# A change to a kernel

A Trainium2 kernel in raw Bass. Each change is traced through the code before it is run; then its result is given, and at the end why.

## The inputs

From the reference program:

~~~python
kernel_name = 'mk_decoder_postln_d1_seqx_r4_370b8a'
~~~

The reference program's inputs, by name, type and shape:

~~~text
x: float32 [2, 512, 1024]
ctx_4096: float32 [2, 1024, 1024]
L0_attn_w_q: float32 [1024, 4096]
L0_attn_w_k: float32 [1024, 1024]
L0_attn_w_v: float32 [1024, 1024]
L0_attn_w_o: float32 [4096, 1024]
L0_attn_w_lq: float32 [1024, 256]
L0_attn_w_lk: float32 [256, 4096]
L0_attn_w_lv: float32 [1024, 4096]
L0_attn_w_lo: float32 [4096, 1024]
L0_xattn_x1_scale: float32 [1]
L0_xattn_x1_zp: float32 [1]
L0_xattn_x2_scale: float32 [1]
L0_xattn_x2_zp: float32 [1]
L0_ffn_weight: float32 [1024, 1024]
~~~

## The kernel

This version passes the check below. Parts that the changes do not touch are left out, as marked.

~~~python
from contextlib import ExitStack
import numpy as np
import concourse.bass as bass
from concourse import mybir
ALU = mybir.AluOpType
ACT = mybir.ActivationFunctionType
F32 = mybir.dt.float32
F32R = mybir.dt.float32r
BF16 = mybir.dt.bfloat16
RMAX = bass.bass_isa.ReduceOp.max
P = 128
B, S, D = 2, 512, 1024
H, KVH, HD = 32, 8, 128
HG = H // KVH
LAT = 256
SC = 1024
FFN = 1024
KT = D // P
TT = S // P
N = 512
EPS = 1e-5
THETA = 10000.0
SCALE = 1.0 / float(np.sqrt(HD))
# ... lines 24 to 41 left out
UNITS = 8
ROPES = 2 * HG + 1
TRI = [(3, 0, 0, 512), (2, 1, 512, 384), (0, 2, 896, 128), (1, 2, 1024, 256)]
PAIR_AT = 256
# ... lines 46 to 51 stand in the diff
def distances(slots):
    last, out = {}, []
    for n, p in enumerate(positions()):
        s = slots[p]
        out.append(n - last[s] if s in last else 0)
        last[s] = n
    return out
def nth_use():
    count, out = {}, []
    for p in positions():
        s = RAW_SLOT[p]
        count[s] = count.get(s, 0) + 1
        out.append(count[s])
# ... lines 65 to 75 stand in the diff
    return b * PER_BATCH + C_LQ + g * CHUNKS + c
def program(nc, wstream, xt, x, ctxt, wf, cos, sin, mask, ident, quant, out):
    ctx = ExitStack()
    with ctx:
        def sem(name):
            return ctx.enter_context(nc.semaphore(name))
        r_dram = nc.dram_tensor("r_scratch", (2, P, TT, N), F32, kind="Internal").ap()
        q2_dram = nc.dram_tensor("q2_scratch", (2 * B * KT, P, N), BF16, kind="Internal").ap()
# ... lines 84 to 86 left out
        def sb(name, shape, dt, stack=ctx):
            return stack.enter_context(nc.sbuf_tensor(name, shape, dt))
        cos_sb, sin_sb, mask_sb = (sb(n, [P, S], F32) for n in ("cos_sb", "sin_sb", "mask_sb"))
# ... lines 90 to 95 stand in the diff
        row_abs = sb("row_abs", [P, NT], F32)
        qv = sb("qv", [P, 4], F32)
        sc = sb("sc", [P, 28], F32)
        q1_sums, q1_shift = sb("q1_sums", [P, NT], F32), sb("q1_shift", [P, NT], F32)
        stage = sb("stage", [P, N], F32)
        stage_q = sb("stage_q", [P, N], BF16)
        col_part = sb("col_part", [P, 2, N], F32)
        stage_w, piece_hi = sb("stage_w", [P, N], F32), sb("piece_hi", [P, N], F32R)
        with ExitStack() as mem:
            xT_hi, xT_lo = (sb(n, [P, KT, S], F32R, mem) for n in ("xT_hi", "xT_lo"))
            lq_hi, lq_lo = (sb(n, [P, 2, S], F32R, mem) for n in ("lq_hi", "lq_lo"))
            v_hi, v_lo = (sb(n, [P, TT, HD], F32R, mem) for n in ("v_hi", "v_lo"))
# ... lines 108 to 110 left out
            probs = sb("probs", [P, 2, SPW], F32, mem)
            pT_hi, pT_lo = (sb(n, [P, SPW], F32R, mem) for n in ("pT_hi", "pT_lo"))
            acc = sb("acc", [P, TT, D], F32, mem)
            o_hi, o_lo = (sb(n, [P, UNITS, S], F32R, mem) for n in ("o_hi", "o_lo"))
            w_raw = sb("w_raw", [P, RAW, N], F32, mem)
            w_hi, w_lo = (sb(n, [P, SPLIT, N], F32R, mem) for n in ("w_hi", "w_lo"))
            q1T = sb("q1T", [P, TT, D], BF16, mem)
        def at(kb, name, shape, dt):
            with ExitStack() as mem:
                if kb:
                    sb(f"ahead_of_{name}", [P, 256 * kb], F32, mem)
                return sb(name, shape, dt, mem)
# ... lines 123 to 128 stand in the diff
        x2T_lo = [at(96, "x2T_lo0", [P, TT, D], F32R), at(148, "x2T_lo1", [P, TT, D], F32R)]
        parked_0, parked = at(112, "parked_0", [P, D], F32), at(80, "parked", [P, TT - 1, D], F32)
        q2 = at(164, "q2", [P, KT, D], BF16)
        q1f, q1 = at(180, "q1f", [P, 2, D], F32), at(188, "q1", [P, 2, D], BF16)
        q1T_1 = at(192, "q1T_1", [P, 2, D], BF16)
        corr1 = at(196, "corr1", [P, D], F32)
        x_first = at(132, "x_first", [P, KT, S], F32)
# ... lines 136 to 148 left out
        BANK_A = [ctx.enter_context(nc.psum_tensor(f"bank_a{i}", [P, N], F32)) for i in range(4)]
        BANK_B = [ctx.enter_context(nc.psum_tensor(f"bank_b{i}", [P, N], F32)) for i in range(4)]
# ... lines 151 to 173 left out
        scores_ready = sem("scores_ready")
        scores_seen = sem("scores_seen")
        masked = sem("masked")
        exped = sem("exped")
        inverted = sem("inverted")
        normed = sem("normed")
# ... lines 180 to 185 stand in the diff
        ln_root, ln_inv, ln_done = sem("ln_root"), sem("ln_inv"), sem("ln_done")
        qv_in = sem("qv_in")
# ... lines 188 to 232 left out
        block = ctx.enter_context(nc.Block())
        @block.sync
        def _(sp):
            def load(b, g, c, pos, n):
# ... lines 237 to 242 left out
                row = chunk(0, g, c)
# ... lines 244 to 337 left out
            for half in range(2):
                part = slice(N * half, N * (half + 1))
# ... lines 340 to 343 left out
        def _(pool):
            def low(b, g, c, pos):
# ... lines 346 to 397 left out
        def _(act):
            def high(b, g, c, pos, n):
                r, s = RAW_SLOT[pos], SPLIT_SLOT[pos]
                if unused(g, c):
                    if c == C_PREV:
                        act.wait_ge(hi_done, chunk(b, g, c))
                        act.sem_inc(hi_done, C_OWN - C_PREV)
# ... lines 405 to 409 left out
                nc.scalar.activation(w_hi[:, s], w_raw[:, r], ACT.Copy).then_inc(hi_done, 1)
# ... lines 411 to 420 left out
            def split_x(b, quarter):
# ... lines 422 to 429 left out
                nc.scalar.activation(xT_hi[:, 2 * quarter:2 * quarter + 2].rearrange("p k n -> p (k n)"),
                                     x_raw[quarter % 2], ACT.Copy).then_inc(x_hi_done, 1)
            def first_high(k):
                act.wait_ge(x_first_in[k], 16)
                nc.scalar.activation(xT_hi[:, k], x_first[:, k], ACT.Copy).then_inc(first_hi_done, 1)
# ... lines 435 to 453 stand in the diff
                act.wait_ge(scalars, 1)
                nc.scalar.activation(spread[:, n:n + 1], moments[:, n, 1:2], ACT.Sqrt,
                                     bias=col(EPS_AT)).then_inc(ln_root, 1)
            def shift_piece(G, j):
                act.wait_ge(stage_in, 16 * (2 * G + j + 1))
                act.wait_ge(scalars, 1)
                nc.scalar.activation(stage[:], stage[:], ACT.Identity, bias=qv[:, 3:4],
                                     scale=col(IS2)).then_inc(affine, 1)
            def piece_high(m):
                act.wait_ge(w_clipped, m + 1)
                wait(act, wf_out, 32 * m)
                nc.scalar.activation(piece_hi[:], stage_w[:], ACT.Copy).then_inc(piece_hi_done, 1)
            def shift_x1(i):
                to = q1f_0 if i < TT else q1f
# ... lines 468 to 472 left out
                nc.scalar.activation(to[:, i % 2], acc[:, i % TT], ACT.Relu, bias=qv[:, 1:2],
                                     scale=col(IS1)).then_inc(q1_shifted, 1)
            def centre_q1(i):
                of = q1f_0 if i < TT else q1f
                to = q1_0[:, i] if i < TT else q1[:, i % 2]
# ... lines 478 to 480 left out
                nc.scalar.activation(to, of[:, i % 2], ACT.Identity, bias=col(NRZ1),
                                     accum_out=q1_sums[:, i:i + 1]).then_inc(q1_done, 1)
            def add_sums(i):
                act.wait_ge(q1_done, i + 1)
                nc.scalar.activation(q1_shift[:, i:i + 1], q1_sums[:, i:i + 1], ACT.Copy,
                                     scale=col(C3)).then_inc(sums_scaled, 1)
                act.wait_ge(sums_scaled, i + 1)
                nc.scalar.activation(acc[:, i % TT], acc[:, i % TT], ACT.Identity,
                                     bias=q1_shift[:, i:i + 1]).then_inc(sums_added, 1)
            def copy_q1T(i):
                act.wait_ge(q1T_ready, i + 1)
                bank = BANK_A[i] if i < TT else BANK_B[i % 2]
                to = q1T[:, i] if i < TT else q1T_1[:, i % 2]
                if i >= TT + 2:
                    act.wait_ge(cross_ready, 2 * TT + 2 * (i - TT - 1))
                nc.scalar.activation(to, bank[:].bitcast(BF16), ACT.Copy).then_inc(q1T_done, 1)
            def load_q2_0():
                act.wait_ge(chunk_used, PER_BATCH)
                act.wait_ge(q2_out, 16 * 2 * KVH)
                for h in range(2):
                    of = q2_dram[0:2 * KT].rearrange("(k h) p n -> h p k n", h=2)
                    act.dma_start(q2_0[h][:], of[h]).then_inc(q2_0_in[h], 16)
# ... lines 503 to 505 left out
            def load_acc(h):
                act.wait_ge(r_out, 16 * (h + 1))
                of = x[1].rearrange("p (t n) -> p t n", t=TT)
                act.dma_start(acc[:, :, N * h:N * (h + 1)], of[:, :, N * h:N * (h + 1)]).then_inc(acc_in, 16)
# ... lines 510 to 525 left out
                    load_acc((28, 30).index(c))
                if c in (26, 28):
                    store_r((26, 28).index(c))
# ... lines 529 to 534 stand in the diff
                        bank = BANK_A if late else BANK_B
                        nc.scalar.activation(lv_hi[:, t], bank[t][:], ACT.Copy).then_inc(lv_hi_done, 1)
                for c in range(CHUNKS):
                    if late and 13 <= c < 16:
# ... lines 539 to 549 stand in the diff
                        act.wait_ge(chunk_used, chunk(b, g, C_Q))
                        nc.scalar.activation(v_raw, BANK_B[1][:], ACT.Copy).then_inc(v_copied, 1)
                    if c == 7:
                        rotated_high(G, 4, keys_hi[:, 0])
                    if c == 9:
                        act.wait_ge(vT_ready, G + 1)
                        nc.scalar.activation(v_hi[:].rearrange("p t n -> p (t n)"), BANK_B[2][:],
                                             ACT.Copy).then_inc(v_hi_done, 1)
                    if c in (8, 19):
                        shift_piece(G, (8, 19).index(c))
                    if b and not tg and c < C_PREV:
# ... lines 561 to 563 left out
                    if c == C_PREV:
                        if not late:
                            latent_values_high()
# ... lines 567 to 588 stand in the diff
                        load_first(act, k)
                    for c in range(C_LQ):
                        first_high(2 * c)
# ... lines 592 to 598 left out
                for l in range(2):
                    act.wait_ge(*((chunk_used, chunk(b, 0, 0)) if l else (lq_ready, b + 1)))
                    nc.scalar.activation(lq_hi[:, l], BANK_B[l][:], ACT.Copy).then_inc(lq_hi_done, 1)
                for c in range(2, AHEAD):
                    high(b, 0, c, c, (0, chunk(b, 0, c)))
# ... lines 604 to 610 stand in the diff
                        if c in (0, 2, 4, 6):
                            split_x(b + 1, c // 2)
            def root(i, n):
                act.wait_ge(moments_ready, n + 1)
                nc.scalar.activation(spread[:, i:i + 1], moments[:, i, 1:2], ACT.Sqrt,
                                     bias=col(EPS_AT)).then_inc(roots_ready, 1)
            def apply_layernorm(i):
# ... lines 618 to 620 left out
                nc.scalar.activation(tile(i), tile(i), ACT.Identity, bias=shift[:, i:i + 1],
                                     scale=spread[:, i:i + 1]).then_inc(x2_done, 1)
            def x2T_high(i):
                for half in range(2):
                    act.wait_ge(x2T_ready, 2 * i + half + 1)
                    nc.scalar.activation(x2T_hi[i // TT][:, i % TT, N * half:N * (half + 1)],
                                         BANK_B[2 * (i % 2) + half][:], ACT.Copy).then_inc(x2T_hi_done, 1)
            def park(t):
                act.wait_ge(ffn_ready, 2 * t + 2)
                for half in range(2):
                    nc.scalar.activation(product_of(t)[:, N * half:N * (half + 1)],
                                         BANK_A[2 * (t % 2) + half][:], ACT.Copy).then_inc(ffn_parked, 1)
# ... lines 633 to 688 left out
        def _(dve):
            def rotate(G, i, bank, ready):
# ... lines 691 to 694 left out
                nc.vector.tensor_tensor(a, bank[:], cos_sb[:], ALU.mult)
                nc.vector.tensor_tensor(r[0:64], bank[64:128], sin_sb[64:128], ALU.mult)
                nc.vector.tensor_tensor(r[64:128], bank[0:64], sin_sb[0:64], ALU.mult).then_inc(rope_read, 1)
                dve.wait_ge(rope_read, ROPES * G + i + 1)
                nc.vector.tensor_tensor(a, a, r, ALU.add).then_inc(rope_sum, 1)
# ... lines 700 to 714 stand in the diff
                dve.wait_ge(inverted, UNITS * G + u + 1)
                for i, (_, _, at, w) in enumerate(TRI):
# ... lines 717 to 731 stand in the diff
                for t in range(TT):
                    dve.wait_ge(*bank_done(part_ready, p, t, used))
# ... lines 734 to 736 left out
                    nc.vector.tensor_tensor(where, BANK_A[t][:], where, ALU.add).then_inc(added, 1)
            def quantise_piece(b, G, j):
# ... lines 739 to 744 left out
                nc.vector.tensor_scalar(stage_q[:], stage[:], ROUND, col(RZ2), ALU.add,
                                        ALU.subtract).then_inc(q2_done, 1)
# ... lines 747 to 760 left out
            def round_x1(i):
                at_i = (q1f_0 if i < TT else q1f)[:, i % 2]
                dve.wait_ge(q1_shifted, i + 1)
                nc.vector.tensor_scalar(at_i, at_i, QMAX, ROUND, ALU.min, ALU.add).then_inc(q1_rounded, 1)
            def cross_residual(t, half):
# ... lines 766 to 769 left out
                nc.vector.scalar_tensor_tensor(out=where, in0=BANK_A[t][:], scalar=col(S12), in1=where,
                                               op0=ALU.mult, op1=ALU.add).then_inc(cross_summed, 1)
# ... lines 772 to 783 left out
            def layernorm_of_x1(b, t):
# ... lines 785 to 788 left out
                nc.vector.tensor_scalar(acc[:, t], acc[:, t], moments[:, n, 0:1], spread[:, n:n + 1],
                                        ALU.subtract, ALU.mult).then_inc(ln_done, 1)
# ... lines 791 to 823 left out
            def group(b, g, first):
                G = g + KVH * b
                p = 4 * KVH * b + 4 * g - 2
                tiles = [(BANK_A[h], bank_done(lk_ready, G, h, chunk(b, g, C_KV)), keys_hi[:, 1 + h], keys_lo[:, 1 + h])
                         for h in range(HG)]
                tiles += [(BANK_B[0], (kv_ready, G + 1), keys_hi[:, 0], keys_lo[:, 0])]
                tiles += [(BANK_A[h], bank_done(q_ready, G, h, chunk(b, g, C_LV)), q_hi[:, h], q_lo[:, h]) for h in range(HG)]
                for i in range(ROPES):
# ... lines 832 to 838 stand in the diff
                        rotated_low(G, i, hi, lo)
                        if first and b == 0:
                            scalar_work()
                        dve.wait_ge(v_hi_done, G + 1)
                        nc.vector.tensor_tensor(v_lo[:].rearrange("p t n -> p (t n)"), BANK_B[2][:],
                                                v_hi[:].bitcast(F32).rearrange("p t n -> p (t n)"),
                                                ALU.subtract).then_inc(v_lo_done, 1)
# ... lines 846 to 860 left out
                def latent_values_low():
                    for t in range(TT):
                        dve.wait_ge(lv_hi_done, TT * G + t + 1)
                        bank = BANK_A if late else BANK_B
                        nc.vector.tensor_tensor(lv_lo[:, t], bank[t][:], lv_hi[:, t].bitcast(F32),
# ... lines 866 to 897 stand in the diff
                nc.vector.tensor_tensor(xT_lo[:, k].rearrange("p k n -> p (k n)"), x_raw[quarter % 2],
                                        xT_hi[:, k].bitcast(F32).rearrange("p k n -> p (k n)"),
                                        ALU.subtract).then_inc(x_lo_done, 1)
# ... lines 901 to 904 left out
            def correct(b, half):
                corr = corr1 if b else corr0
                dve.wait_ge(colsum_ready, 2 * b + half + 1)
                nc.vector.tensor_scalar(corr[:, N * half:N * (half + 1)], BANK_B[2 + half][:], col(C1), col(C2),
                                        ALU.mult, ALU.add).then_inc(corr_done, 1)
            def first_low(c):
                r, s = RAW_SLOT[LQ_POS + c], SPLIT_SLOT[LQ_POS + c]
                dve.wait_ge(hi_done, c + 1)
                nc.vector.tensor_tensor(w_lo[:, s], w_raw[:, r], w_hi[:, s].bitcast(F32),
                                        ALU.subtract).then_inc(lo_done, 1)
            for b in range(B):
                if b == 0:
                    for k in range(KT):
                        dve.wait_ge(first_hi_done, k + 1)
                        nc.vector.tensor_tensor(xT_lo[:, k], x_first[:, k], xT_hi[:, k].bitcast(F32),
                                                ALU.subtract).then_inc(first_lo_done, 1)
                        if k % 2:
                            first_low(k // 2)
                for l in range(2):
                    dve.wait_ge(lq_hi_done, 2 * b + l + 1)
                    nc.vector.tensor_tensor(lq_lo[:, l], BANK_B[l][:], lq_hi[:, l].bitcast(F32),
                                            ALU.subtract).then_inc(lq_lo_done, 1)
# ... lines 927 to 931 left out
                    layernorm_of_x1(0, 0)
                    layernorm_of_x1(0, 1)
# ... lines 934 to 940 stand in the diff
                    x_low(b + 1, 0)
                    x_low(b + 1, 1)
# ... lines 943 to 953 left out
            def layernorm(i, n, done):
                dve.wait_ge(roots_ready, n + 1)
                link(nc.vector.reciprocal(spread[:, i:i + 1], spread[:, i:i + 1]))
                nc.vector.tensor_scalar(tile(i), tile(i), moments[:, i, 0:1], spread[:, i:i + 1],
                                        ALU.subtract, ALU.mult).then_inc(done, 1)
# ... lines 959 to 967 left out
            def x2T_low(i):
                for half in range(2):
                    dve.wait_ge(x2T_hi_done, 2 * i + half + 1)
                    part = slice(N * half, N * (half + 1))
                    nc.vector.tensor_tensor(x2T_lo[i // TT][:, i % TT, part], BANK_B[2 * (i % 2) + half][:],
                                            x2T_hi[i // TT][:, i % TT, part].bitcast(F32),
                                            ALU.subtract).then_inc(x2T_lo_done, 1)
# ... lines 975 to 1066 left out
            for half in range(2):
                where = tile(i)[:, N * half:N * (half + 1)]
                nc.vector.tensor_scalar(where, where, moments[:, i, 0:1], spread[:, i:i + 1],
                                        ALU.subtract, ALU.mult).then_inc(y_done, 1)
        @block.tensor
        def _(pe):
            def product(dst, still, move, start, stop):
                nc.tensor.matmul(dst, still[0], move[0], start=start, stop=False)
                nc.tensor.matmul(dst, still[0], move[1], start=False, stop=False)
                return nc.tensor.matmul(dst, still[1], move[0], start=False, stop=stop)
# ... lines 1077 to 1081 left out
            def scores(G, u, first, late):
                h, latent = unit(u, first)
# ... lines 1084 to 1095 stand in the diff
                    if u == 0 and late:
                        pe.wait_ge(*((rope_read, ROPES * G + HG + 1), (v_copied, G + 1), (v_lo_done, G + 1))[bank])
                    elif u == 0:
                        pe.wait_ge(lv_lo_done, TT * G + bank + 1)
                    if qt:
                        keys = keys_hi[:, of, 0:w], keys_lo[:, of, 0:w]
                        to = BANK_B[bank][:, col:col + w]
                    elif first:
                        keys = keys_hi[:, of, 0:P], keys_lo[:, of, 0:P]
                        to = BANK_B[bank][:, PAIR_AT + P * (u % 2):PAIR_AT + P * (u % 2) + P]
                    else:
# ... lines 1107 to 1127 stand in the diff
                pe.wait_ge(pT_lo_done, 3 * (UNITS * G + u + 1))
                if u == (HG if late else 0):
                    pe.wait_ge(lv_lo_done, TT * G + TT)
                if u == 0:
# ... lines 1132 to 1144 stand in the diff
            def output(b, g, c, pos, i, p, base, free):
                half, u = i // 4, i % 4
                split(b, g, c)
                for t in range(TT):
                    if u == 0:
                        pe.wait_ge(*(free(t) if half == 0 else (added, 4 * p + t + 1)))
                    o = o_hi[:, base + u, P * t:P * (t + 1)], o_lo[:, base + u, P * t:P * (t + 1)]
                    last = product(BANK_A[t][:], o, weights(pos, 0, N), u == 0, u == 3)
# ... lines 1153 to 1161 left out
            def transpose_q1(i):
                pe.wait_ge(q1_done, i + 1)
                bank = BANK_A[i] if i < TT else BANK_B[i % 2]
                of = q1_0[:, i] if i < TT else q1[:, i % 2]
# ... lines 1166 to 1182 left out
            def group(b, g, first):
# ... lines 1184 to 1202 left out
                for c in range(4):
                    split(b, g, C_KV + c)
                    for k in (2 * c, 2 * c + 1):
                        at = 2 * HD * (k % 2)
# ... lines 1207 to 1263 left out
                else:
                    for k in range(KT):
                        latent_values(k, range(TT), BANK_B)
# ... lines 1267 to 1276 stand in the diff
                    if first and b:
                        free = lambda t: (cross_summed, TT + t + 1)
                    output(b, g, C_OWN + i, C_OWN + i, i, p + 2, 0, free)
                def part(slot):
# ... lines 1281 to 1286 left out
                    if late:
                        if slot in LATE_VALUES:
                            latent_values(LATE_VALUES[slot], range(TT), BANK_A)
                        if slot == max(LATE_VALUES):
                            nc.tensor.drain().then_inc(chunk_used, C_OWN - C_PREV)
# ... lines 1292 to 1296 left out
                if first and not late:
                    nc.tensor.drain().then_inc(chunk_used, C_OWN - C_PREV)
                part(0)
                scores(G, 0, first, late)
                part(1)
                scores(G, 1, first, late)
# ... lines 1303 to 1315 stand in the diff
            def latent_queries_first(c):
                n = chunk(0, 0, c - C_LQ) + 1
                steps = [(part, k, l) for part in range(3) for k in (2 * c, 2 * c + 1) for l in range(2)]
                if c == C_LQ - 1:
                    steps.sort(key=lambda a: a[2])
                for part, k, l in steps:
                    if part == 0:
# ... lines 1323 to 1328 left out
                    at = LAT * (k % 2) + P * l
# ... lines 1330 to 1335 left out
            for b in range(B):
                for c in range(C_LQ):
# ... lines 1338 to 1342 left out
                    pairs = [(k, l) for k in (2 * c, 2 * c + 1) for l in range(2)]
                    for k, l in sorted(pairs, key=lambda a: a[1]) if c == C_LQ - 1 else pairs:
                        at = LAT * (k % 2) + P * l
# ... lines 1346 to 1349 left out
                if b:
                    pe.wait_ge(added, 4 * 4 * KVH * b)
                    pe.wait_ge(pT_lo_done, 3 * UNITS * KVH * b)
# ... lines 1353 to 1356 left out
                    group(b, g, False)
                for i in range(C_TAIL // 2):
# ... lines 1359 to 1364 stand in the diff
                        last_output(b, i)
            def transpose_x2(i):
# ... lines 1367 to 1388 left out
            def ffn(i, half):
# ... lines 1390 to 1399 left out
                part = slice(N * half, N * (half + 1))
# ... lines 1401 to 1495 left out
~~~

## The check

Each version is built for the chip and then run in the instruction-level simulator with its race detector on. The run must end, and the outputs must be finite and agree with the reference within bounds. A version can fail by a data race, a semaphore race, a deadlock, NaN or inf, wrong values, a read of memory that it has not written, or a refusal by the build. The simulator fills memory that was never written with NaN and refuses most reads of bytes that still belong to an earlier tile.

## Change 1, to the kernel above

~~~diff
--- before.py
+++ after.py
@@ -46,6 +46,9 @@
 PT = [(0, 0, 0, 512), (1, 1, 512, 384), (3, 1, 896, 128), (2, 2, 1024, 256)]
 SPW = 1280
 PT_BANKS = [(0, 0, 512), (1, 512, 512), (2, 1024, 256)]
+LAST = 2000
+PT_A = [(0, 0, 0, 0, 512), (1, 1, 0, 512, 384), (2, 2, 0, LAST, 256), (3, 2, 256, LAST + 256, 128)]
+PT_B = [(0, 0, 0, 0, 512), (1, 1, 0, 512, 384), (3, 2, 0, LAST + 384, 128), (2, 2, 128, LAST + 512, 256)]
 def positions():
     one = [LQ_POS + c for c in range(C_LQ)] + list(range(CHUNKS)) * KVH + [TAIL_POS + c for c in range(C_TAIL)]
     return one * B
@@ -65,11 +68,22 @@
     return out
 RAW_BACK, SPLIT_BACK, RAW_USE = distances(RAW_SLOT), distances(SPLIT_SLOT), nth_use()
 RAW_PER_GROUP = [RAW_SLOT.count(s) for s in range(RAW)]
-def scores_made(G, u, i):
-    pairs = UNITS // 2 * G + u // 2
-    return 7 * pairs + ((5, 6, 7, 7)[i] if u % 2 else (1, 2, 4, 4)[i])
+def scores_made(G, u, i, first=False):
+    if first:
+        return 28 * G + 7 * (u // 2) + ((5, 6, 7, 7)[i] if u % 2 else (1, 2, 4, 4)[i])
+    return 28 * G + 14 * (u // 4) + (0, 4, 8, 11)[u % 4] + ((1, 2, 0, 3)[i] if u % 4 >= 2 else (1, 2, 4, 4)[i])
 def unit(u, first):
-    return (u % HG, u // HG) if first else (u // 2, u % 2)
+    return (u % HG, u // HG) if first else (2 * (u // 4) + u % 2, u % 4 // 2)
+def masked_before(G, u, first):
+    return 4 * UNITS * G + (4 * u if first else 16 * (u // 4) + (0, 5, 10, 13)[u % 4])
+def pT_places(u, first):
+    if first or u % 4 >= 2:
+        return [(kt, bank, at - N * bank, at, w) for kt, bank, at, w in PT]
+    return (PT_A, PT_B)[u % 2]
+def pT_pieces(u, first):
+    if first or u % 4 >= 2:
+        return PT_BANKS
+    return [(0, 0, 512), (1, 512, 384), (2, LAST + 384 * (u % 2), 384)]
 def unused(g, c):
     return isinstance(g, int) and g == 0 and C_PREV <= c < C_OWN
 def chunk(b, g, c):
@@ -90,6 +104,7 @@
         ident_sb = sb("ident_sb", [P, P], F32)
         ones, ident_b = sb("ones", [P, P], F32), sb("ident_b", [P, P], BF16)
         row_min, row_sum, row_inv = (sb(n, [P, 2, TT], F32) for n in ("row_min", "row_sum", "row_inv"))
+        first_min = sb("first_min", [P, 2], F32)
         stats = sb("stats", [P, NT, 2, 6], F32)
         moments = sb("moments", [P, NT, 2], F32)
         spread, shift = sb("spread", [P, NT], F32), sb("shift", [P, NT], F32)
@@ -123,6 +138,12 @@
         corr0 = at(106, "corr0", [P, D], F32)
         q1_0, q1f_0 = at(132, "q1_0", [P, TT, D], BF16), at(148, "q1f_0", [P, 2, D], F32)
         q2_0 = at(140, "q2_0a", [P, KT, N], BF16), at(156, "q2_0b", [P, KT, N], BF16)
+        first_scores, last_out = at(196, "first_scores", [P, 2, P], F32), at(197, "last_out", [P, 2, P], F32)
+        last_hi, last_lo = at(198, "last_hi", [P, 768], F32R), at(201, "last_lo", [P, 768], F32R)
+        def pT_part(at, w):
+            if at >= LAST:
+                return last_hi[:, at - LAST:at - LAST + w], last_lo[:, at - LAST:at - LAST + w]
+            return pT_hi[:, at:at + w], pT_lo[:, at:at + w]
         wf_hi, wf_lo = at(0, "wf_hi", [P, KT, FFN], F32R), at(32, "wf_lo", [P, KT, FFN], F32R)
         xs = at(64, "xs", [P, TT, D], F32)
         x2T_hi = [at(80, "x2T_hi0", [P, TT, D], F32R), at(132, "x2T_hi1", [P, TT, D], F32R)]
@@ -180,6 +201,8 @@
         pT_ready = sem("pT_ready")
         pT_hi_done, pT_lo_done = sem("pT_hi_done"), sem("pT_lo_done")
         o_ready, o_hi_done, o_lo_done = sem("o_ready"), sem("o_hi_done"), sem("o_lo_done")
+        last_made, last_summed = sem("last_made"), sem("last_summed")
+        last_hi_done, last_lo_done = sem("last_hi_done"), sem("last_lo_done")
         part_ready = sem("part_ready")
         added = sem("added")
         ln_stats, ln_moments = sem("ln_stats"), sem("ln_moments")
@@ -435,19 +458,31 @@
             def rotated_high(G, i, hi):
                 act.wait_ge(rope_sum, ROPES * G + i + 1)
                 nc.scalar.activation(hi, rope_a[i % 2], ACT.Copy).then_inc(rope_hi, 1)
-            def exponentials(G, u):
-                for i, (_, _, at, w) in enumerate(TRI):
-                    act.wait_ge(masked, 4 * (UNITS * G + u) + i + 1)
-                    part = probs[:, u % 2, at:at + w]
-                    nc.scalar.activation(part, part, ACT.Exp, bias=row_min[:, u % 2, i:i + 1], scale=-1.0,
+            def exponentials(G, u, first):
+                before, latent = masked_before(G, u, first), not first and u % 4 >= 2
+                for i, (qt, _, at, w) in enumerate(TRI):
+                    part, low = probs[:, u % 2, at:at + w], row_min[:, u % 2, i:i + 1]
+                    of = part
+                    if latent and qt == 0:
+                        of, low = first_scores[:, u % 2], first_min[:, u % 2:u % 2 + 1]
+                    else:
+                        act.wait_ge(masked, before + (min(i, 2) if latent else i) + 1)
+                    nc.scalar.activation(part, of, ACT.Exp, bias=low, scale=-1.0,
                                          accum_out=row_sum[:, u % 2, i:i + 1]).then_inc(exped, 1)
-            def pT_high(G, u):
-                for i, (bank, at, w) in enumerate(PT_BANKS):
+            def pT_high(G, u, first):
+                for i, (bank, at, w) in enumerate(pT_pieces(u, first)):
                     act.wait_ge(pT_ready, 3 * (UNITS * G + u) + i + 1)
-                    nc.scalar.activation(pT_hi[:, at:at + w], BANK_B[bank][:, 0:w], ACT.Copy).then_inc(pT_hi_done, 1)
-            def o_high(G, u):
+                    nc.scalar.activation(pT_part(at, w)[0], BANK_B[bank][:, 0:w], ACT.Copy).then_inc(pT_hi_done, 1)
+            def o_high(G, u, first):
                 act.wait_ge(o_ready, UNITS * G + u + 1)
-                nc.scalar.activation(o_hi[:, u], BANK_B[3][:], ACT.Copy).then_inc(o_hi_done, 1)
+                w = N
+                if not first and u % 4 < 2:
+                    w = N - P
+                    nc.scalar.activation(last_out[:, u % 2], BANK_B[3][:, w:N], ACT.Copy)
+                nc.scalar.activation(o_hi[:, u, 0:w], BANK_B[3][:, 0:w], ACT.Copy).then_inc(o_hi_done, 1)
+            def last_high(G, j):
+                act.wait_ge(last_summed, 2 * G + j + 1)
+                nc.scalar.activation(o_hi[:, 4 * j:4 * j + 2, N - P:N], last_out[:], ACT.Copy).then_inc(last_hi_done, 1)
             def root_of_x1(b, t):
                 n = TT * b + t
                 act.wait_ge(ln_moments, n + 1)
@@ -529,6 +564,7 @@
             def group(b, g, tg):
                 G = g + KVH * b
                 late = b == 0 and not tg
+                first = not tg
                 def latent_values_high():
                     for t in range(TT):
                         act.wait_ge(*bank_done(lv_ready, G, t, chunk(b, g, C_PREV)))
@@ -539,11 +575,11 @@
                         for h in ((0, 1), (2,), (3,))[c - 13]:
                             rotated_high(G, HG + 1 + h, q_hi[:, h])
                     if late and c == C_OWN - AHEAD:
-                        pT_high(G, 1)
+                        pT_high(G, 1, first)
                         latent_values_high()
                     high_ahead(b, g, c, tg)
                     if c == 1 and tg:
-                        o_high(G - 1, UNITS - 1)
+                        o_high(G - 1, UNITS - 1, False)
                     if 2 <= c < 6:
                         rotated_high(G, c - 2, keys_hi[:, c - 1])
                     if c == 6:
@@ -567,22 +603,27 @@
                         if b and not tg:
                             crossed(c)
                             act.wait_ge(corr_added, TT)
-                        exponentials(G, 0)
+                        exponentials(G, 0, first)
                     if c == C_PREV + 1:
-                        exponentials(G, 1)
+                        exponentials(G, 1, first)
                     if c > C_PREV + 1:
                         u = (c - C_PREV - 2) // 2
                         if c % 2 == 0:
                             if not (late and u == 1):
-                                pT_high(G, u)
+                                pT_high(G, u, first)
+                            if not first and u % 4 == 2:
+                                last_high(G, u // 4)
                         else:
-                            exponentials(G, u + 2) if u + 2 < UNITS else None
-                            o_high(G, u)
+                            exponentials(G, u + 2, first) if u + 2 < UNITS else None
+                            o_high(G, u, first)
                         if b and not tg:
                             crossed(c)
                     if b and c in (12, 29):
                         piece_high(2 * g + (12, 29).index(c))
-                pT_high(G, UNITS - 1)
+                pT_high(G, UNITS - 1, first)
+                if first:
+                    act.wait_ge(last_summed, 2 * G + 2)
+                    act.sem_inc(last_hi_done, 2)
             for b in range(B):
                 if b == 0:
                     for k in range(1, KT, 2):
@@ -604,7 +645,7 @@
                 group(b, 0, 0)
                 with act.Fori(1, KVH) as g:
                     group(b, g, 1)
-                o_high(KVH * (b + 1) - 1, UNITS - 1)
+                o_high(KVH * (b + 1) - 1, UNITS - 1, False)
                 if b + 1 < B:
                     for c in range(C_TAIL):
                         high_ahead(b, KVH, c, KVH)
@@ -700,15 +741,25 @@
             def rotated_low(G, i, hi, lo):
                 dve.wait_ge(rope_hi, ROPES * G + i + 1)
                 nc.vector.tensor_tensor(lo, rope_a[i % 2], hi.bitcast(F32), ALU.subtract).then_inc(rope_lo, 1)
-            def mask_scores(G, u):
+            def mask_scores(G, u, first):
+                def block(to, of, w, low):
+                    nc.vector.tensor_tensor_reduce(
+                        out=to, in0=of, in1=mask_sb[:, N - w:N], scale=-SCALE, scalar=3.4e38, op0=ALU.add,
+                        op1=ALU.min, accum_out=low).then_inc(masked, 1)
                 for i, (qt, bank, at, w) in enumerate(TRI):
-                    col = at - N * bank if qt else PAIR_AT + P * (u % 2)
-                    dve.wait_ge(scores_ready, scores_made(G, u, i))
+                    if qt == 0 and not first and u % 4 >= 2:
+                        continue
+                    col = at - N * bank
+                    if qt == 0:
+                        col = PAIR_AT + P * (u % 2) if first else PAIR_AT
+                    dve.wait_ge(scores_ready, scores_made(G, u, i, first))
+                    if not first and u % 4 == 3 and bank == 2:
+                        dve.wait_ge(last_made, 2 * G + u // 4 + 1)
                     dve.sem_inc(scores_seen, 1)
-                    nc.vector.tensor_tensor_reduce(
-                        out=probs[:, u % 2, at:at + w], in0=BANK_B[bank][:, col:col + w],
-                        in1=mask_sb[:, N - w:N], scale=-SCALE, scalar=3.4e38, op0=ALU.add, op1=ALU.min,
-                        accum_out=row_min[:, u % 2, i:i + 1]).then_inc(masked, 1)
+                    block(probs[:, u % 2, at:at + w], BANK_B[bank][:, col:col + w], w, row_min[:, u % 2, i:i + 1])
+                if not first and u % 4 < 2:
+                    block(first_scores[:, u % 2], BANK_B[2][:, PAIR_AT + P:PAIR_AT + 2 * P], P,
+                          first_min[:, u % 2:u % 2 + 1])
             def normalise(G, u):
                 dve.wait_ge(exped, 4 * (UNITS * G + u + 1))
                 nc.vector.reciprocal(row_inv[:, u % 2], row_sum[:, u % 2]).then_inc(inverted, 1)
@@ -717,15 +768,26 @@
                     part = probs[:, u % 2, at:at + w]
                     nc.vector.tensor_scalar(part, part, row_inv[:, u % 2, i:i + 1], None,
                                             ALU.mult).then_inc(normed, 1)
-            def pT_low(G, u):
-                for i, (bank, at, w) in enumerate(PT_BANKS):
+            def pT_low(G, u, first):
+                for i, (bank, at, w) in enumerate(pT_pieces(u, first)):
+                    hi, lo = pT_part(at, w)
                     dve.wait_ge(pT_hi_done, 3 * (UNITS * G + u) + i + 1)
-                    nc.vector.tensor_tensor(pT_lo[:, at:at + w], BANK_B[bank][:, 0:w],
-                                            pT_hi[:, at:at + w].bitcast(F32), ALU.subtract).then_inc(pT_lo_done, 1)
-            def o_low(G, u):
+                    nc.vector.tensor_tensor(lo, BANK_B[bank][:, 0:w], hi.bitcast(F32),
+                                            ALU.subtract).then_inc(pT_lo_done, 1)
+            def o_low(G, u, first):
                 dve.wait_ge(o_hi_done, UNITS * G + u + 1)
-                nc.vector.tensor_tensor(o_lo[:, u], BANK_B[3][:], o_hi[:, u].bitcast(F32),
+                w = N if first or u % 4 >= 2 else N - P
+                nc.vector.tensor_tensor(o_lo[:, u, 0:w], BANK_B[3][:, 0:w], o_hi[:, u, 0:w].bitcast(F32),
                                         ALU.subtract).then_inc(o_lo_done, 1)
+            def last_sum(G):
+                both = last_out[:].rearrange("p a n -> p (a n)")
+                nc.vector.tensor_tensor(both, BANK_B[2][:, PAIR_AT:PAIR_AT + 2 * P], both,
+                                        ALU.add).then_inc(last_summed, 1)
+            def last_low(G, j):
+                dve.wait_ge(last_hi_done, 2 * G + j + 1)
+                nc.vector.tensor_tensor(o_lo[:, 4 * j:4 * j + 2, N - P:N], last_out[:],
+                                        o_hi[:, 4 * j:4 * j + 2, N - P:N].bitcast(F32),
+                                        ALU.subtract).then_inc(last_lo_done, 1)
             def add_part(b, p, half, used, first):
                 if first:
                     dve.wait_ge(acc_in, 16 * (b + 1 + (half if b else 0)))
@@ -832,7 +894,7 @@
                     bank, ready, hi, lo = tiles[i]
                     rotate(G, i, bank, ready)
                     if i == 1 and not first:
-                        o_low(G - 1, UNITS - 1)
+                        o_low(G - 1, UNITS - 1, False)
                     if i not in (0, HG + 1):
                         rotated_low(G, i - 1, *tiles[i - 1][2:])
                     if i == HG:
@@ -866,32 +928,41 @@
                                                 ALU.subtract).then_inc(lv_lo_done, 1)
                 if not late:
                     latent_values_low()
-                mask_scores(G, 0)
+                mask_scores(G, 0, first)
                 normalise(G, 0)
-                mask_scores(G, 1)
+                mask_scores(G, 1, first)
                 quantise_piece(b, G, 1)
                 for u in range(UNITS):
                     if u < 2 and first and b:
                         for t in range(TT):
                             cross_residual(t, u)
-                    pT_low(G, u)
+                    pT_low(G, u, first)
                     if u + 1 < UNITS:
                         normalise(G, u + 1)
+                    if not first and u % 4 == 2:
+                        last_low(G, u // 4)
                     if u in (0, 2) and not first:
                         add_part(b, p + u // 2, u // 2, chunk(b, g, C_PREV + 4 + 2 * u), False)
                     if u in (4, 6):
                         add_part(b, p + u // 2, u // 2 - 2, chunk(b, g, C_PREV + 4 + 2 * u), first)
                     if u + 2 < UNITS:
-                        mask_scores(G, u + 2)
+                        mask_scores(G, u + 2, first)
                     if late and u == 1:
                         latent_values_low()
                     if u + 1 < UNITS:
-                        o_low(G, u)
+                        o_low(G, u, first)
+                    if not first and u % 4 == 1:
+                        last_sum(G)
                     if u < 2 and first and b:
                         for t in range(TT):
                             half_stats_of_r(t, u)
                     if u == 1:
                         weight_piece(b, g, 1)
+                if first:
+                    dve.wait_ge(last_made, 2 * G + 2)
+                    dve.sem_inc(last_summed, 2)
+                    dve.wait_ge(last_hi_done, 2 * G + 2)
+                    dve.sem_inc(last_lo_done, 2)
             def x_low(b, quarter):
                 dve.wait_ge(x_hi_done, quarter + 1)
                 k = slice(2 * quarter, 2 * quarter + 2)
@@ -934,7 +1005,7 @@
                 group(b, 0, True)
                 with dve.Fori(1, KVH) as g:
                     group(b, g, False)
-                o_low(KVH * (b + 1) - 1, UNITS - 1)
+                o_low(KVH * (b + 1) - 1, UNITS - 1, False)
                 if b + 1 < B:
                     p = 4 * KVH * (b + 1) - 2
                     add_part(b, p, 0, chunk(b, KVH, 4), False)
@@ -1084,12 +1155,12 @@
                 if u == 0:
                     pe.wait_ge(rope_lo, ROPES * G + ROPES)
                 elif u == 1:
-                    pe.wait_ge(masked, 4 * (UNITS * G + 1))
+                    pe.wait_ge(masked, masked_before(G, 1, first))
                 else:
                     pe.wait_ge(pT_lo_done, 3 * (UNITS * G + u - 1))
                 of = (1 + h) * latent
                 for qt, bank, at, w in TRI:
-                    if u % 2 and qt == 0 and not first:
+                    if latent and qt == 0 and not first:
                         continue
                     q = q_hi[:, h, P * qt:P * qt + P], q_lo[:, h, P * qt:P * qt + P]
                     col = at - N * bank
@@ -1107,21 +1178,22 @@
                         keys = keys_hi[:, 0:h + 2:h + 1, 0:P], keys_lo[:, 0:h + 2:h + 1, 0:P]
                         to = BANK_B[bank][:, PAIR_AT:PAIR_AT + 2 * P].rearrange("p (a n) -> p a n", a=2)
                     last = product(to, q, keys, True, True)
-                    if qt or u % 2 == 0:
+                    if qt or u % 2 == 0 or not first:
                         last.then_inc(scores_ready, 1)
-            def transposes(G, u):
+            def transposes(G, u, first):
                 if u + 1 < UNITS:
-                    pe.wait_ge(masked, 4 * (UNITS * G + u + 2))
+                    pe.wait_ge(masked, masked_before(G, u + 2, first))
                 else:
                     pe.wait_ge(pT_lo_done, 3 * (UNITS * G + u))
                 pe.wait_ge(normed, 4 * (UNITS * G + u + 1))
                 row = {qt: at for qt, _, at, _ in TRI}
-                for kt, bank, at, _ in PT:
+                places = pT_places(u, first)
+                for n, (kt, bank, col, _, _) in enumerate(places):
                     for qt in range(kt, TT):
-                        src, dst = row[qt] + P * kt, at - N * bank + P * (qt - kt)
+                        src, dst = row[qt] + P * kt, col + P * (qt - kt)
                         last = nc.tensor.transpose(BANK_B[bank][:, dst:dst + P], probs[:, u % 2, src:src + P],
                                                    ident_sb[:])
-                    if kt != 1:
+                    if n + 1 == TT or places[n + 1][1] != bank:
                         last.then_inc(pT_ready, 1)
             def values(G, u, first, late):
                 h, latent = unit(u, first)
@@ -1132,13 +1204,19 @@
                     pe.wait_ge(v_lo_done, G + 1)
                 else:
                     pe.wait_ge(o_lo_done, UNITS * G + u)
-                for kt, _, at, w in sorted(PT):
+                plain = not first and not latent
+                if plain and u % 2:
+                    product(BANK_B[2][:, PAIR_AT:PAIR_AT + 2 * P], (v_hi[:, TT - 1], v_lo[:, TT - 1]),
+                            pT_part(LAST + 256, 256), True, True).then_inc(last_made, 1)
+                for kt, _, _, at, w in sorted(pT_places(u, first)):
                     if not latent:
                         v = v_hi[:, kt], v_lo[:, kt]
                     else:
                         v = lv_hi[:, kt, HD * h:HD * (h + 1)], lv_lo[:, kt, HD * h:HD * (h + 1)]
-                    p = pT_hi[:, at:at + w], pT_lo[:, at:at + w]
-                    last = product(BANK_B[3][:, P * kt:N], v, p, kt == 0, kt == TT - 1)
+                    if plain and kt == TT - 1:
+                        continue
+                    last = product(BANK_B[3][:, P * kt:N], v, pT_part(at, w), kt == 0,
+                                   kt == TT - (2 if plain else 1))
                 last.then_inc(o_ready, 1)
             def split(b, g, c):
                 pe.wait_ge(lo_done, chunk(b, g, c) + 1)
@@ -1267,10 +1345,13 @@
                 def prev(i):
                     if i == 0:
                         pe.wait_ge(o_lo_done, UNITS * G)
+                        pe.wait_ge(last_lo_done, 2 * G)
                     output(b, g, C_PREV + i, C_PREV + i, i, p, 4, queries_out)
                 def own(i):
                     if i < 4:
                         pe.wait_ge(o_lo_done, UNITS * G + i + 1)
+                    if i == 0 and not first:
+                        pe.wait_ge(last_lo_done, 2 * G + 1)
                     free = queries_out if first else (lambda t: (added, 4 * (p + 1) + t + 1))
                     if late:
                         free = lambda t: (lv_lo_done, TT * G + t + 1)
@@ -1303,13 +1384,15 @@
                 for u in range(UNITS):
                     if u < UNITS - 1:
                         part(2 * u + 2)
-                    transposes(G, u)
+                    transposes(G, u, first)
                     if u < UNITS - 1:
                         part(2 * u + 3)
                     if u + 2 < UNITS:
                         scores(G, u + 2, first, late)
                     if u < UNITS - 1:
                         values(G, u, first, late)
+                if first:
+                    nc.tensor.drain().then_inc(last_made, 2)
             def last_output(b, i):
                 p = 4 * KVH * (b + 1) - 2
                 output(b, KVH, i, TAIL_POS + i, i, p, 4, lambda t: (added, 4 * (p - 1) + t + 1))
@@ -1359,6 +1442,8 @@
                     if i == 1:
                         values(KVH * (b + 1) - 1, UNITS - 1, False, False)
                     pe.wait_ge(o_lo_done, UNITS * KVH * (b + 1) - (3 - i))
+                    if i == 0:
+                        pe.wait_ge(last_lo_done, 2 * KVH * (b + 1))
                     last_output(b, i)
                 if b + 1 < B:
                     for i in range(C_TAIL // 2, C_TAIL):
~~~

### Trace

1. Hunks in order.
- Tables `LAST`, `PT_A`, `PT_B`; `scores_made`, `unit`, `masked_before`, `pT_places`, `pT_pieces`: non-first units become (h, latent) = (0,0),(1,0),(0,1),(1,1),(2,0)...
- New SBUF `first_min`, `first_scores` (196 KiB), `last_out` (197), `last_hi` (198), `last_lo` (201); `pT_part`.
- Four semaphores `last_*`.
- ACT: `exponentials`, `pT_high`, `o_high`, `last_high`, their calls.
- DVE: `mask_scores`, `pT_low`, `o_low`, `last_sum`, `last_low`, their calls.
- PE: `scores`, `transposes`, `values` (new product into `BANK_B[2][:, 256:512]`), new `last_lo_done` waits, drain for `first`.

2. Space. `first_scores` and `last_out` take 1 KiB each, `last_hi` and `last_lo` 3 KiB each, ending at 204 KiB past the persistent base. Of the tiles placed by `at`, the old top was `corr1`, 196 to 200. Printed persistent bytes: cos, sin, mask 6144; `ident_sb`, `ones`, `ident_b` 1280; `stage` 2048; `stage_q` 1024; `col_part` 4096; `stage_w`, `piece_hi` 4096; small tiles under 1 KiB. That is about 19.5 KiB; 19.5 + 204 = 223.5 KiB = 228,864 bytes, against 229,376 active. The Trainium skill, "SBUF — State Buffer", gives about 208 KiB usable once the DMA scratch is reserved, but in the passing code `corr1` already reaches 219.5, so that reserve is not what binds. Small tiles with NT = 8: 1096 bytes including `first_min`; 18,688 + 1,096 + 208,896 = 228,680, which fits by 696 bytes before padding. Lines 84 to 86 are left out. The fit is tight, not refuted.

3. Aliasing. `corr1` (196 to 200) overlaps the new tiles, as does `q1T_1` no longer (192 to 196). The calls of `correct(1, half)` are left out. New tiles are used only in non-first groups; their last use in batch 1 precedes the tail. Whether the `mem` stack reaches 196 KiB: xT 32, lq 8, v 4, probs 10, pT 10, acc 16, o 32, `q1T` 8 give 120, plus omitted tiles and weights; the total cannot be formed.

4. Counts of `scores_ready`, non-first. Unit 0: qt3→1, qt2→2, qt0→3, qt1→4; reading qt0 waits 4 since qt1 shares bank 2. Unit 1: 5 to 8; latent units 3 each: offsets 0, 4, 8, 11, total 14 per four, 28 per group. Latent waits (1,2,–,3) match. First groups keep 7 per pair, 28.

5. Counts of `masked`. Plain units give 4+1 = 5, latent 3: offsets 0, 5, 10, 13, 16. `exponentials` for latent: i=0→1, i=1→2, qt0 no wait, i=3→3. Correct. The unwaited read of `first_scores[:, 0]` at u=2 follows a wait for `masked` ≥ 12, and the write was increment 5 on DVE's queue. Its overwrite at u=4 (`mask_scores(4)`) follows `normalise(3)`, which waits for `exped` through unit 3; `first_scores[:, 1]` is rewritten in `mask_scores(5)`, later still. Closed.

6. Bank 2 contents for plain scores qt0: `keys_hi[:, 0:h+2:h+1]` gives plain keys at 256:384 and latent keys of head h at 384:512. `mask_scores` reads `PAIR_AT` and saves `PAIR_AT + P` under `u % 2`; unit u+2 has the same h. Values agree.

7. `PT_A`: kt2 (256 wide) at bank 2 columns 0:256, kt3 at 256:384, copied to `last[0:384]`. `PT_B`: kt3 at 0:128, kt2 at 128:384, copied to `last[384:768]`. `pT_part(LAST+256, 256)` is `last[256:512]`: kt3 of unit 0, then kt3 of unit 1. Three `pT_ready` increments per unit in each table: banks 0, 1, 2, 2. Transposes of unit u wait for `masked_before(u+2)`, so the fifth block's read of 384:512 is finished.

8. PE order around u=1: `transposes(1)`, `scores(3)`, `values(1)`. `scores(3)` waits `pT_lo_done` ≥ 3·(8G+2), writes bank 2 columns 0:256 for qt1 with increment 14. `values(1)` waits `o_lo_done` ≥ 8G+1 and writes bank 2 columns 256:512. `mask_scores(3)` reads bank 2 only after `last_made` ≥ 2G+1. No collision there. Earlier DVE readers of bank 2: `pT_low(1)`, waited; `mask_scores(2)` preceded `transposes(1)`. Could the `last_made` wait deadlock? `values(1)` needs `o_low(0)`, issued in DVE iteration u=0, and `pT_low(1)`, issued before `mask_scores(3)`. Both precede it.

9. `last_sum` at u=1 has no wait of its own. Its bank 2 read follows the `last_made` wait in `mask_scores(3)`. Its read of `last_out` follows `o_low(1)`, which waits `o_hi_done` ≥ 8G+2. The copy into `last_out[:, 1]` carries no increment; the next ACT instruction does. The Trainium skill, "PSUM — Partial Sum Buffer", calls the ScalarE queue strict FIFO and says engine-attached updates fire on completion; the later copy's increment therefore covers it.

10. Who next writes bank 2 after `last_sum`? PE runs `part(6)`, then `transposes(2)`, whose waits are `masked` ≥ `masked_before(G, 4)` = 32G+16 and `normed` ≥ 4·(8G+3). DVE order in iteration u=1: `pT_low(1)`, `normalise(2)`, `mask_scores(3)` (brings `masked` to 32G+16), `o_low(1)`, `last_sum`. Both waits are met before `last_sum` runs. `transposes(2)` uses `PT`: entry `(2, 2, 1024, 256)` writes bank 2 columns 0:256, while `last_sum` reads bank 2 columns 256:512.

11. Does anything else hold PE back? `part(6)` calls `prev`/`own` outputs; its body is left out. The printed waits there are `lo_done`, `added`, `o_lo_done`, `last_lo_done`. At u=2, slot 6 is `prev(6)` by the order of `add_part`, half 1, u=2: only `split`, waiting on `lo_done` from another path. `prev(4)` waits `added` from `add_part` in iteration 0, before `last_sum`. At u=6, slot 14, `own(6)`: `i < 4` is false; `own(0)` waited `last_lo_done` ≥ 2G+1, which covers the first `last_sum` only. No printed wait on `last_summed` exists on PE. The addresses are disjoint, but the bank is the same on all 128 partitions; the Trainium skill, "PSUM — Partial Sum Buffer", states that a TensorE write and a VectorE read in one bank × quadrant collide even at disjoint columns. These two accesses are unordered.

12. Timing of that pair: `last_sum` follows `values(1)`, `o_high(1)` (behind `exponentials(3)` on ACT) and `o_low(1)`, while PE does `part(6)` and eight transposes before bank 2. The windows are close together.

13. Remaining places. `last_high` waits `last_summed`; `last_low` waits `last_hi_done`; `last_out` is rewritten in `o_high(4)`, which follows `values(4)`, waiting `o_lo_done` ≥ 8G+4, after `last_low` at u=2. First groups pass two counts along the chain with waits on each link, no cycle. Accumulation in bank 3: `start` at kt0, `stop` at kt2 over columns 256:512; data complete. `last_sum` has one PSUM input, legal.

14. Weighing. Counts balance, values agree, and no deadlock appears. Space fits by a few hundred bytes, so a refusal is possible but not shown. The unordered pair on bank 2, `last_sum` against the kt2 transposes of unit 2, first arises in group 1 of batch 0. The forecast is a PSUM bank conflict reported as a data race.

Verdict before the run: it fails with a data race (chance of passing: 33 in 100).

### Result

The version failed with a data race.

~~~text
PsumBankConflict: PSUM bank conflict (core 0): DVE READ(bank_b2) and the earlier PE WRITE(bank_b2) both use PSUM bank 6, partitions 0-31, and nothing orders them: the earlier instruction is PE instruction #1129 and engine DVE is only synchronized with PE instructions through #1107.
Prior Instruction I-8116 :  PE Matmult out=[dt.float32@bank_b2_set+128:[[512, 128], [1, 128]]] in=[dt.float32@ident_sb_set:[[128, 128], [1, 128]], dt.float32@probs_set+256:[[2560, 128], [1, 128]]] start_tensor_calc=True stop_tensor_calc=True is_transpose=True tile_size=(128, 128) tile_position=(0, 0)  update:S[pT_ready]++1
Current Instruction I-4728 : DVE TensorTensor out=[dt.float32@last_out_set:[[256, 128], [1, 256]]] in=[dt.float32@bank_b2_set+256:[[512, 128], [1, 256]], dt.float32@last_out_set:[[256, 128], [1, 256]]] op=AluOpType.add  update:S[last_summed]++1
~~~

## Trying a fix

Steps 10 and 11 found it. The DVE read I-4728 is `last_sum`, bank_b2 from column 256; PE instruction #1129, I-8116, is a transpose into column 128. The transposes of units 2 and 6 need a wait for `last_summed`; later bank 2 writers then follow in queue order.

~~~diff
--- before.py
+++ after.py
@@ -1187,4 +1187,6 @@
                     pe.wait_ge(pT_lo_done, 3 * (UNITS * G + u))
                 pe.wait_ge(normed, 4 * (UNITS * G + u + 1))
+                if not first and u % 4 == 2:
+                    pe.wait_ge(last_summed, 2 * G + u // 4 + 1)
                 row = {qt: at for qt, _, at, _ in TRI}
                 places = pT_places(u, first)
~~~

`last_sum` of unit 1 or 5 needs `o_low`, `o_high` and `values` of that unit, all issued before the transposes of unit 2 or 6, so the wait closes no cycle. The counts are 2G+1 and 2G+2, and first groups add two. What could still fail is hidden by this stop: the tiles from 196 KiB against `corr1`, or an omitted consumer of `scores_seen`. The printed order elsewhere looks sound. Chance of passing: 77 in 100.

The patched version passed the check.

The run confirms that the wait orders each `last_sum` read before the bank 2 transposes of units 2 and 6; the patched version was not run on a chip. The patch cures the fault and keeps the change. It gives up the overlap of all the transposes of those units with `o_low` and `last_sum`. The wait could stand inside the loop, before the bank 2 transposes alone; that placement was not run. The pass shows no fault from the two hidden risks.

## Why change 1 failed

The rule is on the page that step 11 cites: two engines in one bank × quadrant must be ordered, even at disjoint columns. Before the change the `masked` wait sufficed, since the last DVE read of that bank before these transposes was in `mask_scores`; `last_sum` comes after it. By that page a chip is harmed whenever the two accesses overlap: status 1004 and mostly wrong reads.

The trace in hindsight. Steps 10 and 11 decided it. Step 2 is false in "Small tiles with NT = 8: 1096 bytes": they sum to 840, so the total is 228,424, which is 952 bytes under the 229,376 active before padding and any reserve, not "228,680" and "696". The printed persistent tiles come to about 19.1 KiB, not "19.5", so "223.5" is about 0.4 too high, and so is "219.5" as the end of `corr1`. The version built, which settles the space doubt. Step 11 took slot 6 as `prev(6)` and slot 14 as `own(6)` from the left-out body of `part`; the message confirms that nothing orders the pair it reports. Step 3 rested on left-out tiles and calls. Step 9 inferred completion order from ScalarE's FIFO queue; the cited page states the queue but not that order, which stays open for the chip. The patched version passed, so no second fault showed in the check.

To carry over. When a change adds a VectorE read of a PSUM bank after the instruction whose semaphore TensorE waits on, find TensorE's next write to that bank in the same 32-partition quadrants, at any column, and check that a wait on it, or on an instruction before it in TensorE's queue and after TensorE's earlier writes that the read needs, is met only by the new read or by something ordered after it.
